# A change to a kernel

A Trainium2 kernel in Tile for eight cores. Each change is traced through the code before it is run; then its result is given, and at the end why.

## The reference

~~~python
import numpy as np
import jax
import jax.numpy as jnp
def _softmax(x, axis=-1):
    return jax.nn.softmax(x, axis=axis)
def _gelu(x):
    return jax.nn.gelu(x, approximate=True)
def _silu(x):
    return jax.nn.silu(x)
def _sigmoid(x):
    return jax.nn.sigmoid(x)
def _layernorm(x, axis=-1, eps=1e-5):
    m = jnp.mean(x, axis=axis, keepdims=True)
    v = jnp.var(x, axis=axis, keepdims=True)
    return (x - m) / jnp.sqrt(v + eps)
def _scatter_add(tgt, idx, src, axis=0):
    return tgt.at[idx].add(src)
def _segment_sum(src, seg, n):
    return jax.ops.segment_sum(src, seg, n)
kernel_name = 'mk_adj_preln_d2_adj_512_a17071'
def setup_float32(seed: int = 0):
    np.random.seed(seed)
    _w = jnp.asarray
    def _rec_inputs():
        import jax
        import jax.numpy as jnp
        _gk = jax.random.key(0)
        x = -0.0002928 + 1 * jax.random.normal(jax.random.fold_in(_gk, 1), (32, 512, 512), jnp.float32)
        _a = jax.random.bernoulli(jax.random.fold_in(_gk, 2), 0.015625, (512, 512))
        _a = jnp.logical_or(_a, jnp.eye(512, dtype=bool))
        _af = _a.astype(jnp.float32)
        adj = _af
        return x, adj
    x, adj = _rec_inputs()
    def _L0_gnn_setup():
        import jax, jax.numpy as jnp
        import numpy as np
        B, N, D = (4, 2048, 512)
        H, HD = (8, 64)
        key = jax.random.key(0)
        ks = jax.random.split(key, 6)
        x = jax.random.normal(ks[0], (B, N, D), dtype=jnp.float32)
        adj = (jax.random.uniform(ks[1], (N, N)) < 0.1).astype(jnp.float32)
        adj = jnp.maximum(adj, jnp.eye(N, dtype=jnp.float32))
        s = 0.02
        Wq = jax.random.normal(ks[2], (D, H * HD), dtype=jnp.float32) * s
        Wk = jax.random.normal(ks[3], (D, H * HD), dtype=jnp.float32) * s
        Wv = jax.random.normal(ks[4], (D, H * HD), dtype=jnp.float32) * s
        bq = jnp.zeros((H * HD,), dtype=jnp.float32)
        bk = jnp.zeros((H * HD,), dtype=jnp.float32)
        bv = jnp.zeros((H * HD,), dtype=jnp.float32)
        return {'x': x, 'adj': adj, 'Wq': Wq, 'bq': bq, 'Wk': Wk, 'bk': bk, 'Wv': Wv, 'bv': bv}
    _L0_gnn_all = _L0_gnn_setup()
    _L0_gnn_in = {k: v for k, v in _L0_gnn_all.items() if k in ('Wq', 'bq', 'Wk', 'bk', 'Wv', 'bv', )}
    del _L0_gnn_all
    def _L1_gnn_setup():
        import jax, jax.numpy as jnp
        import numpy as np
        B, N, F_IN, F_OUT = (16, 2048, 512, 512)
        key = jax.random.key(0)
        k1, k2, k3 = jax.random.split(key, 3)
        x = jax.random.normal(k1, (B, N, F_IN), dtype=jnp.float32)
        adj = jax.random.uniform(k2, (N, N), dtype=jnp.float32)
        bound = np.sqrt(6.0 / F_OUT)
        weight = jax.random.uniform(k3, (F_IN, F_OUT), dtype=jnp.float32, minval=-bound, maxval=bound)
        bias = jnp.zeros((F_OUT,), dtype=jnp.float32)
        return {'x': x, 'adj': adj, 'weight': weight, 'bias': bias}
    _L1_gnn_all = _L1_gnn_setup()
    _L1_gnn_in = {k: v for k, v in _L1_gnn_all.items() if k in ('weight', 'bias', )}
    del _L1_gnn_all
    return {
        "x": x,
        "adj": adj,
        "L0_gnn_Wq": _L0_gnn_in["Wq"],
        "L0_gnn_bq": _L0_gnn_in["bq"],
        "L0_gnn_Wk": _L0_gnn_in["Wk"],
        "L0_gnn_bk": _L0_gnn_in["bk"],
        "L0_gnn_Wv": _L0_gnn_in["Wv"],
        "L0_gnn_bv": _L0_gnn_in["bv"],
        "L1_gnn_weight": _L1_gnn_in["weight"],
        "L1_gnn_bias": _L1_gnn_in["bias"],
    }
def reference_float32(x, adj, L0_gnn_Wq, L0_gnn_bq, L0_gnn_Wk, L0_gnn_bk, L0_gnn_Wv, L0_gnn_bv, L1_gnn_weight, L1_gnn_bias):
    import jax
    import jax.numpy as jnp
    def _L0_gnn_ref(x, adj, Wq, bq, Wk, bk, Wv, bv):
        import jax, jax.numpy as jnp
        import numpy as np
        B, N, D = (4, 2048, 512)
        H, HD = (8, 64)
        b, n, _ = x.shape
        q = (x @ Wq + bq).reshape(b, n, H, HD)
        k = (x @ Wk + bk).reshape(b, n, H, HD)
        v = (x @ Wv + bv).reshape(b, n, H, HD)
        scores = jnp.einsum('bihd,bjhd->bhij', q, k) / jnp.sqrt(jnp.float32(HD))
        mask = jnp.where(adj == 0, jnp.float32(-1000000000.0), jnp.float32(0.0))
        scores = scores + mask[None, None, :, :]
        weights = jax.nn.softmax(scores, axis=-1)
        out = jnp.einsum('bhij,bjhd->bihd', weights, v)
        return out.reshape(b, n, H * HD)
    def _L1_gnn_ref(x, adj, weight, bias):
        import jax, jax.numpy as jnp
        import numpy as np
        B, N, F_IN, F_OUT = (16, 2048, 512, 512)
        deg = adj.sum(axis=1)
        deg_inv_sqrt = jnp.where(deg > 0, jax.lax.rsqrt(deg), 0.0)
        norm_adj = adj * deg_inv_sqrt[:, None] * deg_inv_sqrt[None, :]
        support = jnp.einsum('bni,io->bno', x, weight)
        output = jnp.einsum('nm,bmo->bno', norm_adj, support)
        return output + bias
    h = jnp.maximum(_layernorm(x, axis=-1), 0.0)
    x = x + _L0_gnn_ref(h, adj, L0_gnn_Wq, L0_gnn_bq, L0_gnn_Wk, L0_gnn_bk, L0_gnn_Wv, L0_gnn_bv)
    h = jnp.maximum(_layernorm(x, axis=-1), 0.0)
    x = x + _L1_gnn_ref(h, adj, L1_gnn_weight, L1_gnn_bias)
    return x
_drawn_inputs = setup_float32
def setup_float32(seed=0):
    import zlib
    import numpy as np
    out = dict(_drawn_inputs(seed))
    spreads = {'L0_gnn_bq': (0.0, 0.8),
     'L0_gnn_bk': (0.0, 0.8),
     'L0_gnn_bv': (0.0, 0.1),
     'L1_gnn_bias': (0.0, 0.1)}
    factors = {'L0_gnn_Wq': 8.0, 'L0_gnn_Wk': 8.0}
    for name, (base, spread) in spreads.items():
        noise = np.random.default_rng([zlib.crc32(name.encode()), seed]).standard_normal(out[name].shape)
        drawn = base * np.exp(spread * noise) if base else spread * noise
        out[name] = jnp.asarray(drawn.astype(out[name].dtype))
    for name, factor in factors.items():
        out[name] = (out[name] * factor).astype(out[name].dtype)
    return out
def setup_inputs():
    return {k: jnp.asarray(v).astype(jnp.bfloat16) for k, v in setup_float32(0).items()}
def reference(**inputs):
    out = reference_float32(**{k: v.astype(jnp.float32) for k, v in inputs.items()})
    return jax.tree.map(lambda v: v.astype(jnp.bfloat16), out)
~~~

## The kernel

This version passes the check below.

~~~python
from concourse import mybir
import concourse.bass as bass
from concourse import replica_groups as rg
from concourse.masks import make_identity
ACT = mybir.ActivationFunctionType
ALU = mybir.AluOpType
F32 = mybir.dt.float32
BF16 = mybir.dt.bfloat16
NB = 4
T = 4
D = 512
H = 8
HD = 64
VW = HD + 1
EPS = 1e-5
RCP_LO, RCP_HI = 1e-25, 1e25
def input_shard_spec():
    return {"x": (("core_a", "core_b", "hbm"), None, None)}
def kernel(tc, ins, outs):
    nc = tc.nc
    out = outs[0]
    x = ins["x"]
    from contextlib import ExitStack
    with ExitStack() as st:
        const = st.enter_context(tc.tile_pool(name="const", bufs=1))
        work = st.enter_context(tc.tile_pool(name="work", bufs=2))
        small = st.enter_context(tc.tile_pool(name="small", bufs=4))
        psS = st.enter_context(tc.tile_pool(name="psS", bufs=2, space=bass.MemoryType.PSUM))
        psV = st.enter_context(tc.tile_pool(name="psV", bufs=1, space=bass.MemoryType.PSUM))
        psG = st.enter_context(tc.tile_pool(name="psG", bufs=3, space=bass.MemoryType.PSUM))
        xs = [const.tile([128, T, D], BF16, name=f"x{b}") for b in range(NB)]
        xv = [x[b].rearrange("(p i) d -> p i d", p=128) for b in range(NB)]
        wq = const.tile([128, 4, D], BF16, name="wq")
        wk = const.tile([128, 4, D], BF16, name="wk")
        wv = const.tile([128, 4, D], BF16, name="wv")
        wl = const.tile([128, 4, D], BF16, name="wl")
        adj = const.tile([128, T, D], BF16, name="adj")
        bqk = const.tile([128, 2, 4], BF16, name="bqk")
        bv = const.tile([128, D], BF16, name="bv")
        bl = const.tile([128, D], BF16, name="bl")
        wview = lambda k: ins[k].rearrange("(c p) o -> p c o", p=128)
        for i in range(T):
            eng = nc.sync if i % 2 == 0 else nc.scalar
            eng.dma_start(out=xs[0][:, i, :], in_=xv[0][:, i, :])
        with nc.allow_non_contiguous_dma("per-partition biases"):
            nc.sync.dma_start(out=bqk[:, 0, :], in_=ins["L0_gnn_bq"].rearrange("(c p) -> p c", p=128))
            nc.scalar.dma_start(out=bqk[:, 1, :], in_=ins["L0_gnn_bk"].rearrange("(c p) -> p c", p=128))
        nc.sync.dma_start(out=wq[:], in_=wview("L0_gnn_Wq"))
        nc.scalar.dma_start(out=wk[:], in_=wview("L0_gnn_Wk"))
        nc.sync.dma_start(out=adj[:], in_=ins["adj"].rearrange("(p i) m -> p i m", p=128))
        nc.sync.dma_start(out=wv[:], in_=wview("L0_gnn_Wv"))
        nc.sync.dma_start(out=bv[:], in_=ins["L0_gnn_bv"][:].partition_broadcast(128))
        nc.sync.dma_start(out=xs[1][:], in_=xv[1])
        nc.sync.dma_start(out=wl[:], in_=wview("L1_gnn_weight"))
        nc.sync.dma_start(out=bl[:], in_=ins["L1_gnn_bias"][:].partition_broadcast(128))
        nc.sync.dma_start(out=xs[2][:], in_=xv[2])
        nc.sync.dma_start(out=xs[3][:], in_=xv[3])
        ident = const.tile([128, 128], BF16, name="ident")
        make_identity(nc, ident[:])
        mhalf = const.tile([128, 4], F32, name="mhalf")
        nc.gpsimd.memset(mhalf[:], -0.5)
        vaug = [const.tile([128, T, H, VW], BF16, name=f"vaug{k}") for k in range(2)]
        for k in range(2):
            nc.gpsimd.memset(vaug[k][:, :, :, HD:VW], 1.0)
        adjT = const.tile([128, T, D], BF16, name="adjT")
        maskT = const.tile([128, T, D], BF16, name="maskT")
        dis = const.tile([128, T], F32, name="dis")
        rcp_all = const.tile([128, NB, T, H], F32, name="rcp_all")
        ov = out.rearrange("(r b) (p i) d -> b p r i d", r=8, p=128)
        ovr = out.rearrange("(r b) (p i) d -> b r p i d", r=8, p=128)
        recv_pool = st.enter_context(tc.tile_pool(name="recv", bufs=1))
        dram_pool = st.enter_context(tc.tile_pool(name="recvd", bufs=1, space=bass.MemoryType.DRAM))
        PIECES = [1, 2, 2, 4]
        recv = {}
        for b in range(NB):
            n = T // PIECES[b]
            for k in range(PIECES[b]):
                if b >= NB - 2:
                    recv[b, k] = recv_pool.tile([128, 7, n, D], BF16, name=f"last{b}{k}")
                else:
                    recv[b, k] = dram_pool.tile([7, 128, n, D], BF16, name=f"early{b}{k}")
        okay = const.tile([128, NB], F32, name="okay")
        votes = const.tile([128, 8, 1], F32, name="votes")
        redo = [dram_pool.tile([7, 128, T, D], BF16, name=f"redo{b}") for b in range(NB)]
        cc = st.enter_context(tc.collective(replica_groups=[list(range(8))], sems=len(recv) + 1 + NB,
                                            shared_outs=[t[:] for t in list(recv.values()) + redo] + [votes[:]]))
        def vote():
            mine = small.tile([128, 1], F32, name="mine")
            nc.vector.tensor_reduce(mine[:], okay[:], axis=mybir.AxisListType.X, op=ALU.min)
            sem = cc.sems[len(recv)]
            inc = cc.remote_dma_broadcast_einops(votes[:], mine[:], remote_sem=sem, repeat="R p f -> S p R f")
            N["vote_inc"] = (sem, inc)
        def send(b, piece=None):
            osb = outs_sb[b]
            if piece is None:
                sl, got, sem, sbuf = slice(0, T), redo[b], cc.sems[len(recv) + 1 + b], False
            else:
                n = T // PIECES[b]
                sl = slice(piece * n, (piece + 1) * n)
                got = recv[b, piece]
                sem = cc.sems[list(recv).index((b, piece))]
                sbuf = b >= NB - 2
            nc.sync.dma_start(out=ov[b][:, 0, sl, :], in_=osb[:, sl, :])
            for arm in tc.SwitchCoreId([mybir.EngineType.Pool, mybir.EngineType.SP], n=128):
                base = arm.logical - arm.logical % 8
                phys = [rg.logical_to_physical_core_id(base + r, arm.node_id_4) for r in range(8)]
                r = arm.logical % 8
                if r:
                    to = rg.CoreAddress.from_physical(phys[0])
                    mask = rg.get_dma_mask_from_physical(phys[r], phys[0])
                    dst = got[:, r - 1, :, :] if sbuf else got[r - 1]
                    cc.remote_dma(dst, osb[:, sl, :], remote_sem=sem, pid=to.pnc, routing_id=to.rid, dma_engine_mask=mask)
                else:
                    total = sum(bin(rg.get_dma_mask_from_physical(phys[q], phys[0])).count("1") for q in range(1, 8))
                    if (b, piece) == (0, 0):
                        cc.wait_entry_barrier(synchronizes=[got[:]])
                    cc.wait_inc(sem, total, acquire=[got[:]])
                    if sbuf:
                        nc.sync.dma_start(out=ov[b][:, 1:8, sl, :], in_=got[:])
                    else:
                        nc.sync.dma_start(out=ovr[b][1:8, :, sl, :], in_=got[:])
        part = [0, ""]
        class Step:
            def __init__(self, engs, fn, deps=(), psum=None):
                self.engs, self.fn, self.deps, self.psum = engs, fn, list(deps), psum
                self.releases, self.late, self.end, self.part = [], 1e9, None, part[:]
        steps, order = [], []
        PE, DV, AC, PL, SP = "PE", "DVE", "ACT", "Pool", "SP"
        def step(engs, fn, *deps, psum=None, war=()):
            flat = []
            for d in deps:
                flat += d if isinstance(d, (list, tuple)) else [d]
            n = Step(dict(engs), fn, flat + list(war), psum)
            steps.append(n)
            for d in flat:
                if d.psum:
                    d.releases.append(n)
            return n
        def loaded(t):
            n = Step({}, None)
            n.end = t
            return n
        vec = {DV: nc.vector, PL: nc.gpsimd}
        def copy(eng, out, in_):
            if eng == AC:
                nc.scalar.copy(out, in_)
            else:
                nc.vector.tensor_copy(out, in_)
        ld_x = [[loaded(2.5 + 0.4 * i) for i in range(T)]] + [[loaded(t)] * T for t in (12.6, 16.2, 17.8)]
        ld_w = {"q": loaded(5.8), "k": loaded(7.4), "adj": loaded(9.0), "v": loaded(10.6), "bv": loaded(11.0),
                "l": loaded(14.2), "bl": loaded(14.6)}
        xns, hTs, QTs, KTs, ws, x2s, xb1s, h2s, aTs, outs_sb = ({} for _ in range(10))
        ln1s, ln2s = {}, {}
        def stats(src, mv, sl):
            st6 = small.tile([128, 2, 6], F32, name="st6", bufs=8)
            for i in range(sl.start, sl.stop):
                nc.vector.bn_stats(st6[:, i - sl.start, :], src[:, i, :])
            for i in range(sl.start, sl.stop):
                nc.vector.bn_aggr(mv[:, i, :], st6[:, i - sl.start, :])
        def var_eps(lns, sl):
            ve = lns[3]
            nc.vector.tensor_scalar(ve[:, sl], lns[0][:, sl, 1], EPS, None, op0=ALU.add)
        def power(lns, sl):
            nc.gpsimd.tensor_tensor(lns[1][:, sl], lns[3][:, sl], mhalf[:, sl], op=ALU.pow)
        def ln_tiles(d, b, k):
            if b not in d:
                d[b] = (small.tile([128, T, 2], F32, name=f"mv{k}"), small.tile([128, T], F32, name=f"rstd{k}"),
                        small.tile([128, T], F32, name=f"nmr{k}"), small.tile([128, T], F32, name=f"ve{k}"))
            return d[b]
        N = {}
        for b in range(NB):
            part[:] = b, "project"
            for i0 in (0, 2):
                i1 = i0 + 2
                sl = slice(i0, i1)
                def f(eng, b=b, sl=sl):
                    lns = ln_tiles(ln1s, b, 1)
                    stats(xs[b], lns[0], sl)
                v = step({DV: 1.5}, f, ld_x[b][i0:i1])
                v = step({DV: 0.13}, lambda eng, b=b, sl=sl: var_eps(ln1s[b], sl), v)
                r = step({PL: 0.67}, lambda eng, b=b, sl=sl: power(ln1s[b], sl), v)
                for i in range(i0, i1):
                    def f(eng, b=b, i=i):
                        if b not in xns:
                            xns[b] = work.tile([128, T, D], BF16, name="xn", bufs=2)
                        mv, rstd = ln1s[b][:2]
                        vec[eng].tensor_scalar(xns[b][:, i, :], xs[b][:, i, :], mv[:, i, 0:1], rstd[:, i:i + 1],
                                               op0=ALU.subtract, op1=ALU.mult)
                    N["xn", b, i] = step({DV: 0.35, PL: 1.1} if b else {DV: 0.35}, f, r,
                                         war=[N["tr", b - 2, h] for h in range(2) if b > 1])
            for h in range(2):
                def f(eng, b=b, h=h):
                    ps = N["ps", b, h] = psG.tile([128, 2, D], BF16, name="psg")
                    for i in range(T):
                        for c in range(2):
                            dt = 2 * h + c
                            nc.tensor.transpose(ps[:, c, i * 128:(i + 1) * 128], xns[b][:, i, dt * 128:(dt + 1) * 128], ident[:])
                N["tr", b, h] = step({PE: 0.9}, f, [N["xn", b, i] for i in range(T)], psum="G")
                def f(eng, b=b, h=h):
                    if b not in hTs:
                        hTs[b] = work.tile([128, 4, D], BF16, name="hT", bufs=2)
                    dst, ps = hTs[b][:, 2 * h:2 * h + 2, :], N["ps", b, h]
                    if eng == AC:
                        nc.scalar.activation(dst, ps[:], ACT.Relu)
                    else:
                        nc.vector.tensor_scalar(dst, ps[:], 0.0, None, op0=ALU.max)
                N["hT", b, h] = step({AC: 0.92, DV: 1.2}, f, N["tr", b, h], war=N["P", b - 2] if b > 1 else [])
            hT = [N["hT", b, h] for h in range(2)]
            reads = []
            for p in range(4):
                for k, (dst, w, nm) in enumerate(((QTs, wq, "q"), (KTs, wk, "k"))):
                    def f(eng, b=b, p=p, k=k, w=w):
                        ps = N["psq", b, p, k] = psG.tile([128, D], F32, name="psg")
                        for c in range(4):
                            nc.tensor.matmul(ps[:], w[:, c, p * 128:(p + 1) * 128], hTs[b][:, c, :], start=c == 0, stop=c == 3)
                    m = N["mq", b, p, k] = step({PE: 1.05}, f, hT, ld_w[nm], psum="G")
                    def f(eng, b=b, p=p, k=k, dst=dst, nm=nm):
                        if b not in dst:
                            dst[b] = work.tile([128, 4, D], BF16, name="QT" if k == 0 else "KT")
                        ps = N["psq", b, p, k]
                        if eng == AC:
                            nc.scalar.activation(dst[b][:, p, :], ps[:], ACT.Identity, bias=bqk[:, k, p:p + 1])
                        else:
                            nc.vector.tensor_scalar(dst[b][:, p, :], ps[:], bqk[:, k, p:p + 1], None, op0=ALU.add)
                    N["qk", b, p, k] = step({AC: 0.58, DV: 0.67}, f, m, war=N["S", b - 2] if b > 1 else [])
                    reads.append(m)
            for j in range(T):
                def f(eng, b=b, j=j):
                    ps = N["psv", b, j] = psG.tile([128, D], F32, name="psg")
                    for c in range(4):
                        nc.tensor.matmul(ps[:], hTs[b][:, c, j * 128:(j + 1) * 128], wv[:, c, :], start=c == 0, stop=c == 3)
                m = N["mv", b, j] = step({PE: 1.05}, f, hT, ld_w["v"], psum="G")
                def f(eng, b=b, j=j):
                    copy(eng, vaug[b % 2][:, j, :, 0:HD], N["psv", b, j][:].rearrange("p (h d) -> p h d", h=H))
                N["v", b, j] = step({AC: 0.49, DV: 0.62}, f, m, war=N["A", b - 2] if b > 1 else [])
                reads.append(m)
            N["P", b] = reads
            if b == 0:
                part[1] = "adjacency"
                deg = small.tile([128, T], F32, name="deg")
                pos = small.tile([128, T], F32, name="pos")
                for h in range(2):
                    def f(eng, h=h):
                        ps = N["psa", h] = psG.tile([128, 2, D], BF16, name="psg")
                        cols = adj[:].rearrange("p i (q j) -> p i q j", j=T)
                        for c in range(2):
                            for i in range(T):
                                nc.tensor.transpose(ps[:, c, i * 128:(i + 1) * 128], cols[:, i, :, 2 * h + c], ident[:])
                    m = N["tra", h] = step({PE: 0.9}, f, ld_w["adj"], psum="G")
                    sl = slice(2 * h, 2 * h + 2)
                    N["adjT", h] = step({AC: 0.92}, lambda eng, h=h, sl=sl: nc.scalar.copy(adjT[:, sl, :], N["psa", h][:]), m)
                    N["mask", h] = step({DV: 0.35}, lambda eng, sl=sl: nc.vector.tensor_scalar(
                        maskT[:, sl, :], adjT[:, sl, :], 0.0, None, op0=ALU.not_equal), N["adjT", h])
                dg = [step({DV: 0.6}, lambda eng, i=i: nc.vector.tensor_reduce(
                    deg[:, i:i + 1], adj[:, i, :], axis=mybir.AxisListType.X, op=ALU.add), ld_w["adj"]) for i in range(T)]
                def f(eng):
                    nc.vector.tensor_scalar(pos[:], deg[:], 0.0, None, op0=ALU.is_gt)
                    nc.vector.tensor_scalar(deg[:], deg[:], 1e-30, None, op0=ALU.max)
                dp = step({DV: 0.3}, f, dg)
                dw = step({PL: 1.0}, lambda eng: nc.gpsimd.tensor_tensor(dis[:], deg[:], mhalf[:], op=ALU.pow), dp)
                dd = step({DV: 0.1}, lambda eng: nc.vector.tensor_tensor(dis[:], dis[:], pos[:], op=ALU.mult), dw)
                N["adjS"] = [step({DV: 0.28, PL: 1.1}, lambda eng, j=j: vec[eng].tensor_scalar(
                    adjT[:, j, :], adjT[:, j, :], dis[:, j:j + 1], None, op0=ALU.mult), dd, N["mask", j // 2]) for j in range(T)]
            part[1] = "project"
            def f(eng, b=b):
                xb1s[b] = work.tile([128, T, D], BF16, name="xb1", bufs=1)
                vec[eng].tensor_tensor(xb1s[b][:], xs[b][:], bv[:].unsqueeze(1).to_broadcast([128, T, D]), op=ALU.add)
            N["xb", b] = step({PL: 4.0}, f, ld_x[b], ld_w["bv"], [N["add", b - 1, i] for i in range(T) if b > 0])
            N["A", b], N["S", b], N["norm", b] = [], [], {}
            part[1] = "attend"
            for p in range(4):
                for j in range(T):
                    def f(eng, b=b, p=p, j=j):
                        ps = N["pss", b, p, j] = psS.tile([128, 2, D], F32, name="pss")
                        for hh in range(2):
                            r = slice(64 * hh, 64 * hh + 64)
                            nc.tensor.matmul(ps[:, hh, :], KTs[b][r, p, j * 128:(j + 1) * 128], QTs[b][r, p, :], start=True, stop=True)
                    m = N["sc", b, p, j] = step({PE: 0.4}, f, N["qk", b, p, 0], N["qk", b, p, 1], psum="S")
                    N["S", b].append(m)
                    def f(eng, b=b, p=p, j=j):
                        if (b, p) not in ws:
                            ws[b, p] = work.tile([128, T, 2, D], BF16, name="w", bufs=2)
                        nc.scalar.activation(ws[b, p][:, j, :, :], N["pss", b, p, j][:], ACT.Exp, scale=0.125)
                    q = 4 * b + p - 2
                    m = N["ex", b, p, j] = step({AC: 0.91}, f, m, war=[N["at", q // 4, q % 4, h] for h in range(2) if q >= 0])
                    def f(eng, b=b, p=p, j=j):
                        w = ws[b, p][:, j, :, :]
                        vec[eng].tensor_tensor(w, w, maskT[:, j, :].unsqueeze(1).to_broadcast([128, 2, D]), op=ALU.mult)
                    N["mk", b, p, j] = step({DV: 0.61}, f, m, N["mask", j // 2])
                for h in range(2):
                    pool = "S" if (b, p, h) == (NB - 1, 3, 1) else "V"
                    def f(eng, b=b, p=p, h=h, pool=pool):
                        pl, nm = (psS, "pss") if pool == "S" else (psV, "psv")
                        ps = N["pst", b, p, h] = pl.tile([128, 2, 2, VW], F32, name=nm)
                        w = ws[b, p]
                        for ii in range(2):
                            i = 2 * h + ii
                            for hh in range(2):
                                for j in range(T):
                                    nc.tensor.matmul(ps[:, ii, hh, :], w[:, j, hh, i * 128:(i + 1) * 128],
                                                     vaug[b % 2][:, j, 2 * p + hh, :], start=j == 0, stop=j == T - 1)
                    m = N["at", b, p, h] = step({PE: 0.65}, f, [N["mk", b, p, j] for j in range(T)],
                                                [N["v", b, j] for j in range(T)], psum=pool)
                    N["A", b].append(m)
                    def f(eng, b=b, p=p, h=h):
                        if b not in x2s:
                            x2s[b] = work.tile([128, T, D], BF16, name="x2", bufs=3)
                        ps = N["pst", b, p, h]
                        rc = rcp_all[:, b, 2 * h:2 * h + 2, 2 * p:2 * p + 2]
                        nc.vector.reciprocal(rc, ps[:, :, :, HD])
                        o = x2s[b][:, 2 * h:2 * h + 2, p * 128:(p + 1) * 128].rearrange("p i (h d) -> p i h d", h=2)
                        nc.vector.tensor_tensor(o, ps[:, :, :, 0:HD], rc.unsqueeze(3).to_broadcast([128, 2, 2, HD]), op=ALU.mult)
                    N["norm", b][p, h] = step({DV: 0.56}, f, m)
            def f(eng, b=b):
                rc = rcp_all[:, b, :, :].rearrange("p i h -> p (i h)")
                ok = small.tile([128, T * H], F32, name="ok")
                nc.vector.tensor_scalar(ok[:], rc, RCP_LO, None, op0=ALU.is_gt)
                nc.vector.scalar_tensor_tensor(ok[:], rc, RCP_HI, ok[:], op0=ALU.is_lt, op1=ALU.mult)
                nc.vector.tensor_reduce(okay[:, b:b + 1], ok[:], axis=mybir.AxisListType.X, op=ALU.min)
            N["ok", b] = step({DV: 0.5}, f, list(N["norm", b].values()))
            part[1] = "finish"
            last = b == NB - 1
            if last:
                st_half = small.tile([128, T, 2, 6], F32, name="sth", bufs=1)
                def f(eng, b=b):
                    x2 = x2s[b]
                    nc.gpsimd.tensor_tensor(x2[:, :, 0:256], x2[:, :, 0:256], xb1s[b][:, :, 0:256], op=ALU.add)
                left = step({PL: 2.1}, f, N["xb", b], [N["norm", b][p, h] for p in range(2) for h in range(2)])
                bl0 = [step({DV: 0.34}, lambda eng, i=i, b=b: nc.vector.bn_stats(st_half[:, i, 0, :], x2s[b][:, i, 0:256]), left)
                       for i in range(T)]
            for h in range(2):
                sl = slice(2 * h, 2 * h + 2)
                if last:
                    def f(eng, b=b, sl=sl):
                        x2 = x2s[b]
                        nc.vector.tensor_tensor(x2[:, sl, 256:512], x2[:, sl, 256:512], xb1s[b][:, sl, 256:512], op=ALU.add)
                    ad = step({DV: 0.45}, f, left, N["norm", b][2, h], N["norm", b][3, h])
                    for i in (2 * h, 2 * h + 1):
                        N["add", b, i] = ad
                    def f(eng, b=b, h=h):
                        mv = ln_tiles(ln2s, b, 2)[0]
                        for i in (2 * h, 2 * h + 1):
                            nc.vector.bn_stats(st_half[:, i, 1, :], x2s[b][:, i, 256:512])
                        for i in (2 * h, 2 * h + 1):
                            nc.vector.bn_aggr(mv[:, i, :], st_half[:, i, :, :])
                    ss = [step({DV: 1.1}, f, ad, bl0)]
                else:
                    ss = None
                    for i in (2 * h, 2 * h + 1):
                        def f(eng, b=b, i=i):
                            vec[eng].tensor_tensor(x2s[b][:, i, :], x2s[b][:, i, :], xb1s[b][:, i, :], op=ALU.add)
                        N["add", b, i] = step({DV: 0.36, PL: 1.1}, f, N["xb", b], [N["norm", b][p, h] for p in range(4)])
                    ss = step({DV: 1.5}, lambda eng, b=b, sl=sl: stats(x2s[b], ln_tiles(ln2s, b, 2)[0], sl),
                              [N["add", b, i] for i in (2 * h, 2 * h + 1)])
                v = step({DV: 0.12}, lambda eng, b=b, sl=sl: var_eps(ln2s[b], sl), ss)
                r = step({PL: 0.7}, lambda eng, b=b, sl=sl: power(ln2s[b], sl), v)
                def f(eng, b=b, sl=sl):
                    mv, rstd, nmr = ln2s[b][:3]
                    nc.vector.scalar_tensor_tensor(nmr[:, sl], mv[:, sl, 0], -1.0, rstd[:, sl], op0=ALU.mult, op1=ALU.mult)
                nm = step({DV: 0.1}, f, r)
                for i in (2 * h, 2 * h + 1):
                    def f(eng, b=b, i=i):
                        if b not in h2s:
                            h2s[b] = work.tile([128, T, D], BF16, name="h2", bufs=1)
                        rstd, nmr = ln2s[b][1:3]
                        o = h2s[b][:, i, :]
                        if eng == AC:
                            nc.scalar.activation(o, x2s[b][:, i, :], ACT.Relu, bias=nmr[:, i:i + 1], scale=rstd[:, i:i + 1])
                        else:
                            nc.vector.tensor_scalar(o, x2s[b][:, i, :], rstd[:, i:i + 1], nmr[:, i:i + 1], op0=ALU.mult, op1=ALU.add)
                            nc.vector.tensor_scalar(o, o, 0.0, None, op0=ALU.max)
                    N["h2", b, i] = step({AC: 0.72, DV: 0.68}, f, nm, war=N["G", b - 1] if b > 0 else [])
            N["bias", b] = []
            for h in range(2):
                def f(eng, b=b, h=h):
                    x2 = x2s[b][:, 2 * h:2 * h + 2, :]
                    vec[eng].tensor_tensor(x2, x2, bl[:].unsqueeze(1).to_broadcast([128, 2, D]), op=ALU.add)
                N["bias", b].append(step({DV: 0.62} if last else {PL: 2.05}, f, N["h2", b, 2 * h], N["h2", b, 2 * h + 1]))
            N["G", b], N["O", b], N["send", b] = [], [], []
            h2 = [N["h2", b, i] for i in range(T)]
            if not last:
                ev = []
                for c in range(4):
                    def f(eng, b=b, c=c):
                        ps = N["psg", b, c] = psG.tile([128, D], F32, name="psg")
                        for m in range(T):
                            nc.tensor.matmul(ps[:], h2s[b][:, m, c * 128:(c + 1) * 128], adjT[:, m, :], start=m == 0, stop=m == T - 1)
                    m = step({PE: 1.05}, f, h2, N["adjS"], psum="G")
                    N["G", b].append(m)
                    def f(eng, b=b, c=c):
                        if b not in aTs:
                            aTs[b] = work.tile([128, 4, D], BF16, name="aT", bufs=1)
                        copy(eng, aTs[b][:, c, :], N["psg", b, c][:])
                    ev.append(step({AC: 0.49, DV: 0.62}, f, m, war=N["O", b - 1] if b > 0 else []))
                for i in range(T):
                    def f(eng, b=b, i=i):
                        ps = N["pso", b, i] = psG.tile([128, D], F32, name="psg")
                        for c in range(4):
                            nc.tensor.matmul(ps[:], aTs[b][:, c, i * 128:(i + 1) * 128], wl[:, c, :], start=c == 0, stop=c == 3)
                    N["O", b].append(step({PE: 1.05}, f, ev, ld_w["l"], psum="G"))
            else:
                tl = {}
                for i in range(T):
                    for h in range(2):
                        def f(eng, b=b, h=h, i=i):
                            for cp in range(2):
                                if i == 0:
                                    tl[h, cp] = (psS.tile([128, 2, D], F32, name="pss")[:, 0, :] if h == 0 else
                                                 psG.tile([128, D], F32, name="psg")[:])
                                ps = tl[h, cp].rearrange("p (c n) -> p c n", c=2)
                                for c in range(2):
                                    nc.tensor.matmul(ps[:, c, :], h2s[b][:, i, (2 * cp + c) * 128:(2 * cp + c + 1) * 128],
                                                     adjT[:, i, h * 256:(h + 1) * 256], start=i == 0 and c == 0, stop=i == T - 1,
                                                     skip_group_check=True)
                        m = step({PE: 0.55}, f, h2[i], N["norm", b][3, 1] if i == 0 else [], N["adjS"],
                                 psum=("SG"[h] * 2 if i == 0 else None))
                        N["G", b].append(m)
                ev = {}
                for h in range(2):
                    for cp in range(2):
                        def f(eng, h=h, cp=cp):
                            t = ev["t", h, cp] = work.tile([128, 2, 256], BF16, name=f"aH{h}{cp}", bufs=1)
                            copy(eng, t[:], tl[h, cp].rearrange("p (c n) -> p c n", c=2))
                        ev[h, cp] = step({AC: 0.49} if cp == 0 else {DV: 0.62}, f, N["G", b][h::2])
                for i in range(T):
                    def f(eng, b=b, i=i):
                        ps = N["pso", b, i] = psS.tile([128, 2, D], F32, name="pss")[:, 0, :]
                        for c in range(4):
                            nc.tensor.matmul(ps, ev["t", i // 2, c // 2][:, c % 2, i % 2 * 128:(i % 2 + 1) * 128], wl[:, c, :],
                                             start=c == 0, stop=c == 3)
                    N["O", b].append(step({PE: 1.05}, f, ev[i // 2, 0], ev[i // 2, 1], psum="S"))
            for i in range(T):
                def f(eng, b=b, i=i):
                    if b not in outs_sb:
                        outs_sb[b] = work.tile([128, T, D], BF16, name="osb", bufs=2)
                    nc.vector.scalar_tensor_tensor(outs_sb[b][:, i, :], N["pso", b, i][:], dis[:, i:i + 1], x2s[b][:, i, :],
                                                   op0=ALU.mult, op1=ALU.add)
                N["osb", b, i] = step({DV: 0.67}, f, N["O", b][i], N["bias", b][i // 2], N["send", b - 2] if b > 1 else [])
            part[1] = "send"
            if last:
                N["vote"] = step({PL: 0.5}, lambda eng: vote(), [N["ok", q] for q in range(NB)], N["send", b - 1])
            n = T // PIECES[b]
            for k in range(PIECES[b]):
                N["send", b].append(step({PL: 0.9}, lambda eng, b=b, k=k: send(b, k), [N["osb", b, i] for i in range(k * n, k * n + n)],
                                         N["send", b][-1:] or (N["send", b - 1] if b > 0 else []), N["vote"] if last else []))
        def due(b):
            qk = lambda p: [N["mq", b, p, 0], N["mq", b, p, 1]]
            v = [N["mv", b, j] for j in range(T)]
            if b == 0:
                return v[:2] + qk(1) + v[2:] + qk(2) + qk(3), [1, 1, 2, 2, 2, 2, 4, 4, 6, 6]
            tr = [N["tr", b, 0], N["tr", b, 1]]
            return tr + qk(0) + qk(1) + v + qk(2) + qk(3), [8 * b + k for k in (0, 0, 0, 0, 2, 2, 2, 2, 2, 2, 4, 4, 6, 6)]
        NS = 8 * NB
        dues = [list(zip(*due(b))) for b in range(NB)]
        lag = [[(f, NS) for f in N["G", b] + N["O", b]] for b in range(NB - 1)]
        d2, d3 = dues[2], dues[3]
        fill = dues[0] + dues[1] + d2[:6] + lag[0] + d2[6:]
        fill += d3[:6] + lag[1][:6] + d3[6:10] + lag[1][6:] + d3[10:]
        plan, done = [], 0
        for k in range(NS - 4):
            upto = max([len(fill) * (k + 1) // (NS - 4)] + [n + 1 for n, (f, d) in enumerate(fill) if d <= k + 1])
            plan.append([f for f, d in fill[done:upto]])
            done = upto
        l2 = [f for f, d in lag[2]]
        plan += [l2[0:2], l2[2:4], l2[4:6], l2[6:8]]
        order += [N["tr", 0, 0], N["tr", 0, 1], N["mq", 0, 0, 0], N["mq", 0, 0, 1], N["tra", 0], N["tra", 1]]
        for k in range(NS + 2):
            b, p, g = k // 8, k % 8 // 2, k % 2
            if k < NS:
                order += [N["sc", b, p, 2 * g], N["sc", b, p, 2 * g + 1]] + plan[k]
            if k >= 2:
                q = k - 2
                order.append(N["at", q // 8, q % 8 // 2, q % 2])
        order += N["G", NB - 1] + N["O", NB - 1]
        assert len(set(order)) == len(order) == sum(PE in n.engs for n in steps)
        GAP = 0.2
        t = 6.0
        for n in order:
            n.late = t
            t += n.engs[PE]
        rank = {n: k for k, n in enumerate(order)}
        for b in range(NB):
            for i in range(T):
                N["osb", b, i].late = N["O", b][i].late + 3.0
        for n in reversed(steps):
            if PE not in n.engs and n.late > 1e8 and not any(n in m.deps for m in steps):
                n.late = 1e6
        for n in reversed(steps):
            for d in n.deps:
                if PE not in d.engs and d.end is None:
                    d.late = min(d.late, n.late - min(d.engs.values()) - GAP)
        WINDOW = 8
        free = {e: 0.0 for e in (PE, DV, AC, PL)}
        rings = {"G": [[]] * 3, "S": [[]] * 2, "V": [[]]}
        todo, pe_todo = [n for n in steps if PE not in n.engs], list(order)
        emitted = []
        def ready(n, eng):
            at = free[eng]
            for d in n.deps:
                if d.end is None:
                    return None
                at = max(at, d.end + (0.05 if getattr(d, "on", None) == eng else GAP))
            for c in range(len(n.psum or "")):
                for d in rings[n.psum[0]][c - len(rings[n.psum[0]])]:
                    if d.end is None:
                        return None
                    at = max(at, d.end + GAP)
            return at
        while todo or pe_todo:
            best = None
            for eng in (PE, DV, AC, PL):
                cands = []
                for n in (pe_todo[:WINDOW] if eng == PE else todo):
                    if eng in n.engs:
                        at = ready(n, eng)
                        if at is not None:
                            if len(n.engs) > 1 and any(
                                    (r := ready(n, o)) is not None and r + n.engs[o] < at + n.engs[eng] - 1e-6 for o in n.engs if o != eng):
                                continue
                            cands.append((at, rank[n] if eng == PE else n.late, n))
                if not cands:
                    continue
                first = min(c[0] for c in cands)
                at, _, n = min((c for c in cands if c[0] <= first + 0.1), key=lambda c: c[1])
                if best is None or at < best[0]:
                    best = (at, eng, n)
            at, eng, n = best
            n.on, n.end = eng, at + n.engs[eng]
            free[eng] = n.end
            (pe_todo if eng == PE else todo).remove(n)
            for c in n.psum or "":
                rings[c] = rings[c][1:] + [n.releases]
            emitted.append((at, n))
        ET = mybir.EngineType
        with tc.manual_schedule(engines={ET.PE, ET.DVE, ET.Activation, ET.Pool, ET.SP}):
            for at, n in emitted:
                n.fn(n.on)
            sem, inc = N["vote_inc"]
            cc.wait_inc(sem, inc, acquire=[votes[:]])
            ones = const.tile([128, 1], F32, name="ones")
            nc.vector.memset(ones[:], 1.0)
            ps = psV.tile([1, 8], F32, name="psv")
            nc.tensor.matmul(ps[:], ones[:], votes[:, :, 0], start=True, stop=True)
            least = small.tile([1, 1], F32, name="least")
            nc.vector.tensor_reduce(least[:], ps[:], axis=mybir.AxisListType.X, op=ALU.min)
            again = small.tile([1, 1], mybir.dt.int32, name="again")
            nc.vector.tensor_scalar(again[:], least[:], 128.0, None, op0=ALU.is_lt)
        def attend_max(b):
            x2s[b] = work.tile([128, T, D], BF16, name="x2", bufs=3)
            for h in range(H):
                p, r = h // 2, slice(64 * (h % 2), 64 * (h % 2) + 64)
                for i in range(T):
                    room = work.tile([128, T, 2, D], BF16, name="w", bufs=2)[:].rearrange("p j h d -> p (j h d)")
                    neg, sm = room[:, 0:2 * D].bitcast(F32), room[:, 2 * D:4 * D].bitcast(F32)
                    e, eT = room[:, 4 * D:5 * D], room[:, 5 * D:6 * D]
                    ps = psG.tile([128, D], F32, name="psg")
                    nc.tensor.matmul(ps[:], QTs[b][r, p, i * 128:(i + 1) * 128], KTs[b][r, p, :], start=True, stop=True)
                    nc.vector.tensor_scalar(neg.rearrange("p (j q) -> p j q", j=T), adj[:, i, :].rearrange("p (q j) -> p j q", j=T),
                                            0.0, -1e9, op0=ALU.is_equal, op1=ALU.mult)
                    nc.vector.scalar_tensor_tensor(sm, ps[:], 0.125, neg, op0=ALU.mult, op1=ALU.add)
                    top = small.tile([128, 1], F32, name="top")
                    nc.vector.tensor_reduce(top[:], sm, axis=mybir.AxisListType.X, op=ALU.max)
                    nc.vector.tensor_scalar(top[:], top[:], -1.0, None, op0=ALU.mult)
                    nc.scalar.activation(e, sm, ACT.Exp, bias=top[:])
                    pt = psS.tile([128, T, 128], BF16, name="pss")
                    for j in range(T):
                        nc.tensor.transpose(pt[:, j, :], e[:, j * 128:(j + 1) * 128], ident[:])
                    nc.vector.tensor_copy(eT.rearrange("p (j q) -> p j q", j=T), pt[:])
                    po = psV.tile([128, 2, 2, VW], F32, name="psv")[:, 0, 0, :]
                    for j in range(T):
                        nc.tensor.matmul(po, eT[:, j * 128:(j + 1) * 128], vaug[b % 2][:, j, h, :], start=j == 0, stop=j == T - 1)
                    rc = small.tile([128, 1], F32, name="rc")
                    nc.vector.reciprocal(rc[:], po[:, HD:VW])
                    nc.vector.tensor_scalar(x2s[b][:, i, h * HD:(h + 1) * HD], po[:, 0:HD], rc[:], None, op0=ALU.mult)
        flag = nc.values_load(again[0:1, 0:1], min_val=0, max_val=1)
        with tc.If(flag != 0, preferred_fallthrough_block=False):
            for d in (xns, hTs, QTs, KTs, x2s, xb1s, h2s, aTs, outs_sb, ln1s, ln2s):
                d.clear()
            for b in range(NB):
                mine = [n for n in steps if n.part[0] == b]
                for stage in ("project", "attend", "finish"):
                    if stage == "attend":
                        attend_max(b)
                    else:
                        for n in mine:
                            if n.part[1] == stage:
                                n.fn(next(iter(n.engs)))
                send(b)
~~~

## The check

Each version is built for the chip and then run in the instruction-level simulator with its race detector on. The run must end, and the outputs must be finite and agree with the reference within bounds. A version can fail by a data race, a semaphore race, a deadlock, NaN or inf, wrong values, a read of memory that it has not written, or a refusal by the build. The simulator fills memory that was never written with NaN and refuses most reads of bytes that still belong to an earlier tile. Tile gives a tile its slot at its first write; tiles of one tag take their slots in the order in which the code first writes them, while other ready work may be reordered; a deadlock over slots is found when the kernel is built.

## Change 1, to the kernel above

~~~diff
--- before.py
+++ after.py
@@ -57,6 +57,8 @@
         nc.sync.dma_start(out=xs[3][:], in_=xv[3])
         ident = const.tile([128, 128], BF16, name="ident")
         make_identity(nc, ident[:])
+        big = const.tile([128, 1], F32, name='big')
+        nc.gpsimd.memset(big[:], 40.0)
         mhalf = const.tile([128, 4], F32, name="mhalf")
         nc.gpsimd.memset(mhalf[:], -0.5)
         vaug = [const.tile([128, T, H, VW], BF16, name=f"vaug{k}") for k in range(2)]
@@ -280,7 +282,7 @@
                     def f(eng, b=b, p=p, j=j):
                         if (b, p) not in ws:
                             ws[b, p] = work.tile([128, T, 2, D], BF16, name="w", bufs=2)
-                        nc.scalar.activation(ws[b, p][:, j, :, :], N["pss", b, p, j][:], ACT.Exp, scale=0.125)
+                        nc.scalar.activation(ws[b, p][:, j, :, :], N["pss", b, p, j][:], ACT.Exp, scale=0.12, bias=big[:])
                     q = 4 * b + p - 2
                     m = N["ex", b, p, j] = step({AC: 0.91}, f, m, war=[N["at", q // 4, q % 4, h] for h in range(2) if q >= 0])
                     def f(eng, b=b, p=p, j=j):
~~~

### Trace

1. Hunk 1 adds `big`, a [128,1] F32 tile in the bufs=1 pool `const`, filled with 40.0 by GpSimd. Hunk 2 changes the first-pass Exp from `scale=0.125` to `scale=0.12, bias=big[:]`. It touches the `w` tiles, which feed `pst`, `rcp_all`, `okay`, `votes` and `again`. No PSUM tag, semaphore or loop changes.

2. Is the operand legal and written? ScalarE takes a [128,1] per-partition bias pointer from SBUF. `nc.gpsimd.memset(big[:], 40.0)` writes all 128 partitions under that name before the schedule section, and Tile orders the tracked read after it. `big` has its own slot and is never rewritten.

3. Space, per partition: const about 55 KiB (x 16, weights 16, adj/adjT/maskT 12, vaug 8.1, biases 2, remainder about 1). Work is 8+8+8+8+16+4+12+4+4+8+4 = 84 KiB. The SBUF receive tiles take 2×28 = 56 KiB. With about 3 KiB of small tiles the sum is near 198 KiB against about 208, so one padded 4-byte tile fits.

4. Does the bias alter the softmax? The factor e^40 = 2.35e17 multiplies both the values and the ones column of `vaug`, so it cancels. The scale does not: 0.12 against 1/sqrt(64) = 0.125 flattens the first pass by 4%. With large scores that gives wrong first-pass weights. Whether they survive depends on the vote.

5. Size of scores: relu of a normalised x has mean square 0.5; the weights have deviation 0.02·8 = 0.16. A q element has variance 512·0.5·0.0256 = 6.6, plus 0.64 from the bias, about 7.2. A score over 64 elements divided by 8 has deviation about 7.2.

6. The vote: `is_gt` RCP_LO needs a sum below 1e25, so the unbiased sum must stay below 1e25/2.35e17 = 4.2e7 = e^17.6. A neighbour's true score above 17.6/0.96 = 18.3 breaks that, about 2.5 deviations. With roughly 9 neighbours in 512 rows, 8 heads and 4 batches per core, over 100,000 scores, many rows exceed it. `ok` gets 0, `okay` 0, `mine` 0.

7. The ones-matmul adds each core's 128 votes; a 0 gives a count below 128, so `is_lt` 128.0 sets `again` to 1. Votes are broadcast, so all eight cores enter `tc.If(flag != 0`. The earlier suspicion therefore moves to the redo branch.

8. Does first-pass overflow occur? fp32 and bf16 reach e^88.7, needing a true score above 50.7, about seven deviations. Over some 67 million products the largest is likely in the forties, so e^85 or less. Should one overflow, inf·0 in the mask gives NaN; comparison with NaN should still vote 0, and the redo does not read those values. This margin is not wide.

9. Redo values: the dictionaries are cleared, and `xs`, `adj`, `wq` and the ones columns of `vaug` are never spoiled. "project" rebuilds xn, hT, QT, KT, v and xb1 from `xs`. "adjacency" is skipped, so scaled `adjT` is not scaled twice. `attend_max` uses 0.125, the -1e9 mask and the row maximum, independent of `big`.

10. Its layout: key column j*128+q is node 4q+j; `adj[:, i, :].rearrange("p (q j) -> p j q"` gives that order. `room` is 8·512 bf16: `neg` takes 0–1023, `sm` 1024–2047, `e` 2048–2559, `eT` 2560–3071. No overlap.

11. Redo slots: in "finish" for b=3 the G matmuls hold two `pss` and two `psg` slots (of 2 and 3); the evacuations precede the O tiles in code, so slots free in order. This is outside the manual schedule, so Tile orders it.

12. Redo sends: `send(b)` uses `redo[b]` and `cc.sems[len(recv) + 1 + b]`, indices 10 to 13 of 14 (9 pieces plus the vote), each used once. No increment from the first pass reaches them. The second writes to `out` follow the first under Tile's tracking of DRAM accesses; on core 0 `wait_inc(... acquire=[got[:]])` precedes reading `redo`.

13. Weighing: the first pass gives values that are off, but the vote certainly rejects them and every batch is recomputed exactly and overwritten. The riskiest new access is the Exp with `bias=big[:]`, closed by the memset. Residual risks are overflow on the way and a fault in the branch now run. The forecast is a pass.

Verdict before the run: it passes the check (chance of passing: 77 in 100).

### Result

The version passed the check.

## Why change 1 passed

A near version produced NaN or inf:

~~~text
concourse.bass_interp.WorkerFailure: Worker process crashed during simulation: 1 (exit code 1), 2 (exit code 1), 3 (exit code 1), 4 (exit code 1), 5 (exit code 1), 6 (exit code 1), 7 (exit code 1), 8 (exit code 1)
Worker 1 raised bass_rust.NonfiniteError: dt.float32@pss_293_set:[[1024, 128], [1, 1024]]_acted has 964 nonfinite elements, 0.7354736328125%
(The other workers' errors are in this exception's `raised`, and on stderr.)
~~~

From that version to this one:

~~~diff
--- before.py
+++ after.py
@@ -59,5 +59,5 @@
         make_identity(nc, ident[:])
         big = const.tile([128, 1], F32, name='big')
-        nc.gpsimd.memset(big[:], 75.0)
+        nc.gpsimd.memset(big[:], 40.0)
         mhalf = const.tile([128, 4], F32, name="mhalf")
         nc.gpsimd.memset(mhalf[:], -0.5)
@@ -283,5 +283,5 @@
                         if (b, p) not in ws:
                             ws[b, p] = work.tile([128, T, 2, D], BF16, name="w", bufs=2)
-                        nc.scalar.activation(ws[b, p][:, j, :, :], N["pss", b, p, j][:], ACT.Exp, scale=0.125, bias=big[:])
+                        nc.scalar.activation(ws[b, p][:, j, :, :], N["pss", b, p, j][:], ACT.Exp, scale=0.12, bias=big[:])
                     q = 4 * b + p - 2
                     m = N["ex", b, p, j] = step({AC: 0.91}, f, m, war=[N["at", q // 4, q % 4, h] for h in range(2) if q >= 0])
~~~

The easiest place to break is the first-pass Exp. The factor from `bias=big[:]` cancels in the softmax only while the Exp itself stays in fp32's range: a result stays finite only while 0.12 times the raw product plus 40 is below about 88.7. The line that keeps it there is `nc.gpsimd.memset(big[:], 40.0)` together with `scale=0.12`: a score at the reference's 0.125 scale may reach about 50.7 before it overflows.

The near version had 75.0 and `scale=0.125`, so any score above about 13.7 overflowed. Its message is a `NonfiniteError` on a `pss` tile with the suffix `_acted`, 964 nonfinite elements of 128 by 1024: the Exp's own result. The simulator stopped there, so the vote never had a chance to reject the values.

With finite values, and once the vote fires, the wrong scale and large sums do not stay in the output; the vote tests only the sums, so the wrong scale alone would not trip it. `RCP_LO` rejects a reciprocal below 1e-25, `is_lt` 128.0 sets `again`, and the `tc.If(flag != 0` branch recomputes every batch with `attend_max`, which uses 0.125 and the row maximum, then sends it again. That the vote fired here is inferred from the code; the pass message does not print the flag.

On a chip. No chip run of this version is shown, and a pass in the simulator leaves that open.

The trace in hindsight. The forecast was right. Steps 6, 7 and 9 carry the argument: by the code the vote rejects and the redo is independent of `big`.

Step 8 is false in implying that an overflow would be survived: "comparison with NaN should still vote 0, and the redo does not read those values". The near version's message shows that a nonfinite Exp result ends the run at that instruction, so no vote would follow. Its bound of 50.7 recounts correctly, (88.7 − 40)/0.96, and is what mattered.

Step 5's score spread is an estimate, and steps 6, 8 and 13 rest on it, so step 13's "certainly" claims too much; the pass settles that no score overflowed, and that the redo branch or the first pass gave values within bounds. The printed result does not itself show which one ran.

To carry over. When a bias is added inside an Exp that a later vote guards, check the largest exponent against fp32's limit first, since the simulator stops at a nonfinite result before the vote can reject it. Then check that the changed sums do cross the vote's threshold, and that the fallback path does not depend on the changed operand.
